# A change to a kernel

A Trainium2 kernel in Tile. Each change is traced through the code before it is run; then its result is given, and at the end why.

## The inputs

From the reference program:

~~~python
kernel_name = 'mk_adj_preln_d2_adj_512_122af1'
def setup_inputs(seed: int = 0):
    np.random.seed(seed)
    _w = jnp.asarray
    def _rec_inputs():
        import jax
        import jax.numpy as jnp
        _gk = jax.random.key(seed)
        x = -0.0002928 + 1 * jax.random.normal(jax.random.fold_in(_gk, 1), (3327, 512), jnp.float32)
        _a = jax.random.bernoulli(jax.random.fold_in(_gk, 2), 0.00480914, (3327, 3327))
        _a = jnp.logical_or(_a, jnp.swapaxes(_a, -1, -2))
        _a = jnp.logical_or(_a, jnp.eye(3327, dtype=bool))
        _af = _a.astype(jnp.float32)
        _af = _af * jax.random.uniform(jax.random.fold_in(_gk, 3), (3327, 3327), jnp.float32, 0.05, 5.41998)
        adj = _af
        return x, adj
    x, adj = _rec_inputs()
    def _L0_gnn_setup():
        import jax, jax.numpy as jnp
        import numpy as np
        N = 8192
        D = 512
        key = jax.random.key(seed)
        ks = jax.random.split(key, 6)
        s = 1.0 / np.sqrt(D)
        return {'x': jax.random.normal(ks[0], (N, D), jnp.float32), 'spatial_encoding': jax.random.normal(ks[1], (N, N), jnp.float32), 'edge_encoding': jax.random.normal(ks[2], (N, N), jnp.float32), 'Wq': jax.random.normal(ks[3], (D, D), jnp.float32) * s, 'bq': jnp.zeros((D,), jnp.float32), 'Wk': jax.random.normal(ks[4], (D, D), jnp.float32) * s, 'bk': jnp.zeros((D,), jnp.float32), 'Wv': jax.random.normal(ks[5], (D, D), jnp.float32) * s, 'bv': jnp.zeros((D,), jnp.float32)}
    _L0_gnn_all = _L0_gnn_setup()
    _L0_gnn_in = {k: v for k, v in _L0_gnn_all.items() if k in ('Wq', 'bq', 'Wk', 'bk', 'Wv', 'bv', )}
    del _L0_gnn_all
    def _L1_gnn_setup():
        import jax, jax.numpy as jnp
        import numpy as np
        N = 4096
        D_IN = 512
        D_OUT = 512
        key = jax.random.key(seed)
        k1, k2, k3 = jax.random.split(key, 3)
        X = jax.random.normal(k1, (N, D_IN), dtype=jnp.float32)
        A = jax.random.uniform(k2, (N, N), dtype=jnp.float32)
        W = jax.random.normal(k3, (D_OUT, D_IN), dtype=jnp.float32) * (1.0 / np.sqrt(D_IN))
        return {'X': X, 'A': A, 'W': W}
    _L1_gnn_all = _L1_gnn_setup()
    _L1_gnn_in = {k: v for k, v in _L1_gnn_all.items() if k in ('W', )}
    del _L1_gnn_all
    return {
        "x": x,
        "adj": adj,
        "L0_gnn_Wq": _L0_gnn_in["Wq"],
        "L0_gnn_bq": _L0_gnn_in["bq"],
        "L0_gnn_Wk": _L0_gnn_in["Wk"],
        "L0_gnn_bk": _L0_gnn_in["bk"],
        "L0_gnn_Wv": _L0_gnn_in["Wv"],
        "L0_gnn_bv": _L0_gnn_in["bv"],
        "L1_gnn_W": _L1_gnn_in["W"],
    }
~~~

## The kernel

This version passes the check below. Parts that the changes do not touch are left out, as marked.

~~~python
import itertools
import math
from contextlib import ExitStack, contextmanager
import concourse.bass as bass
import concourse.tile as tile
from concourse import mybir
from concourse.masks import make_identity
from concourse._compat import with_exitstack
F32 = mybir.dt.float32
AF = mybir.ActivationFunctionType
ALU = mybir.AluOpType
AX = mybir.AxisListType
P = 128
# ... lines 14 to 17 left out
ORDER = ("p5", "p1", "p6", "p7", "p2", "p3", "p4")
B_OF = {"p1": "B11", "p2": "B21", "p3": "B22", "p4": "T4", "p5": "T1", "p6": "T2", "p7": "T3"}
A_OF = {"p1": "A11", "p2": "A12", "p3": "S4", "p4": "A22", "p5": "S1", "p6": "S2", "p7": "S3"}
SUMS = ("S3", "S1", "S2", "S4")
HALF = 13
PAIRS = 6
STRIPS = (0, 14)
HT = (7, 6)
H = tuple(n * P for n in HT)
Q = tuple(n * P // 2 for n in HT)
ROW = tuple(STRIPS[s] + y * HT[s] + k for y in range(2) for s in range(2) for k in range(HT[s]))
@with_exitstack
def graph_layers_kernel(
# ... lines 31 to 39 left out
    w1T: bass.AP,
    out: bass.AP,
    bad: bass.AP,
):
    nc = tc.nc
    N = out.shape[0]
    NP, D = x.shape
    DC = D // P
    NT = NP // P
    scale = 1.0 / math.sqrt(D)
    E = D // 2
# ... lines 51 to 56 left out
    arena = ctx.enter_context(tc.tile_pool(name="arena", bufs=1))
    banks = ctx.enter_context(tc.tile_pool(name="banks", bufs=1, space=bass.MemoryType.PSUM))
    def large(k, shape, name):
        return arena.tile(shape, F32, name=name, tag=f"large{k}")
    def mid(k, shape, name):
        return arena.tile(shape, F32, name=name, tag=f"mid{k}")
    def half(k, shape, name):
        return arena.tile(shape, F32, name=name, tag=f"half{k}")
    def bank(k, name):
        return banks.tile([P, BW], F32, name=name, tag=f"bank{k}")
    def ring(*slots):
        turn = itertools.cycle(slots)
        def take(shape, name):
            kind, k = next(turn)
            return kind(k, shape, name)
        return take
    @contextmanager
    def in_order(*engines):
        traced = nc.cur_bb.bb.instructions
        before = traced[-1]
        yield
        begin = next(k for k in reversed(range(len(traced))) if traced[k] is before) + 1
        last = {}
        for ins in traced[begin:]:
            if ins.engine in engines:
                if ins.engine in last:
                    tc.add_manual_dep(ins, last[ins.engine].name,
                                      mybir.DependencyInfo(mybir.DependencyClass.NoSync, mybir.DependencyReason.DATA),
                                      reason="in_order")
                last[ins.engine] = ins
    const = ctx.enter_context(tc.tile_pool(name="const", bufs=1))
    dram = ctx.enter_context(tc.tile_pool(name="dram", bufs=1, space=bass.MemoryType.DRAM))
    small = ctx.enter_context(tc.tile_pool(name="small", bufs=4))
    ident = const.tile([P, P], F32, name="ident")
    make_identity(nc, ident)
    mhalf = const.tile([P, 1], F32, name="mhalf")
    nc.vector.memset(mhalf, -0.5)
    ones = const.tile([P, 1], F32, name="ones")
    nc.vector.memset(ones, 1.0)
    pad = const.tile([P, 1], F32, name="pad")
    nc.vector.memset(pad, 0.0)
    if N < NP:
        nc.gpsimd.affine_select(pad, pad, pattern=[[0, 1]], compare_op=ALU.is_gt, fill=-1000.0,
                                base=N - (NT - 1) * P, channel_multiplier=-1)
    padding = const.tile([P, 1], F32, name="padding")
    nc.vector.tensor_scalar(padding, pad, -1e-3, None, op0=ALU.mult)
    bq_sb = const.tile([P, DC], F32, name="bq_sb")
    tot = const.tile([P, NT], F32, name="tot")
    E_AT = {"A12": 0, "A22": 1, "A11": 2, "S1": 3, "S3": 4, "S2": 5, "S4": 6}
    qd = dram.tile([P, DC, NP], F32, name="qd")
    pd = [[dram.tile([P, len(E_AT), H[s]], F32, name=f"p{s}_{t}") for t in range(HALF)] for s in range(2)]
    sumd = [[dram.tile([P, len(SUMS), H[s]], F32, name=f"sum{s}_{t}") for t in range(HALF)] for s in range(2)]
    totd = dram.tile([1, NP], F32, name="totd")
    x1d = [dram.tile([P, D], F32, name=f"x1d{i}") for i in range(NT)]
    rowd = [[dram.tile([P, D], F32, name=f"row{g}_{i}") for i in range(NT)] for g in range(3)]
    t2d = [[dram.tile([P, 4, P], F32, name=f"t2{g}_{t}") for t in range(PAIRS + 1)] for g in range(3)]
    def four_sums(o, g):
# ... lines 114 to 121 stand in the diff
    def diagonal(a, r0, c0):
        lo, hi = max(r0, c0), min(r0 + P, c0 + a.shape[-1])
        return (slice(lo - c0, hi - c0), ident[:, lo - r0 : hi - r0]) if lo < hi else None
    def norm(src):
        st = small.tile([P, 6], F32, name="st")
        nc.vector.bn_stats(st, src)
        mv = small.tile([P, 2], F32, name="mv")
        nc.vector.bn_aggr(mv, st)
        ve = small.tile([P, 1], F32, name="ve")
        nc.vector.tensor_scalar(ve, mv[:, 1:2], EPS, None, op0=ALU.add)
        rstd = small.tile([P, 1], F32, name="rstd")
        nc.gpsimd.tensor_tensor(rstd, ve, mhalf, op=ALU.pow)
        def bias():
            nb = small.tile([P, 1], F32, name="nb")
            nc.vector.scalar_tensor_tensor(nb, mv[:, 0:1], -1.0, rstd, op0=ALU.mult, op1=ALU.mult)
# ... lines 137 to 140 left out
    A = {"m1": 0, "p2": 1, "p4": 2, "p5": 3, "p6": 4, "p7": 5, "p3": 6}
    B = {"m1": 0, "p2": 2, "p3": 3, "p5": 4, "p6": 5, "p7": 6, "p4": 7}
    hp = [large(k, [P, 7, 2, n * P], f"hp{k}") for k, (_, n) in enumerate(PACKS)]
    def h_of(t, product, c):
        k = next(k for k, (a, n) in enumerate(PACKS) if a <= t < a + n)
        o = (t - PACKS[k][0]) * P
        return hp[k][:, A[product], c, o : o + P]
    def psum_ring(*ks):
        turn = itertools.cycle(ks)
        return lambda name: bank(next(turn), name)
    x_bank, y_bank, z_bank, tp_bank = psum_ring(0, 1), psum_ring(2, 3), psum_ring(4, 5), psum_ring(6, 7)
    class Chain:
        before = None
        def __init__(self, product, first, more, last):
            X, Y, Z = x_bank("X"), y_bank("Y"), z_bank("Z")
            product(Y, "m1", True)
            first(0, Y, -1)
            product(Z, "p5", True)
            first(3, Z, -1)
            product(X, "p2", True)
            more(0, X)
            product(Y, "p6", False)
            first(1, Y, -1)
            Chain.finish()
            product(Z, "p3", False)
            more(1, Z)
            product(Y, "p7", False)
            more(3, Y)
            def rest():
                product(Y, "p4", False)
                first(2, Y, 1)
                last()
            Chain.before = rest
        @staticmethod
        def finish():
# ... lines 176 to 182 stand in the diff
        queue.dma_start(xt, x[ROW[i] * P : (ROW[i] + 1) * P])
        return xt
    order = [(k, t + y * HALF) for k in TURN for t in range(PACKS[k][0], sum(PACKS[k])) for y in range(2)]
    def blocks(slots, name):
        return [b[:, k] for b in (half(j, [P, 2, 2, E], name) for j in slots) for k in range(2)]
    w_q, w_k = ([half(k, [P, 2, D], name) for k in slots] for name, slots in (("wq", (0, 1)), ("wk", (2, 3))))
    first = {}
    for c in range(DC):
        for w, src, queue in ((w_q, wq, nc.sync), (w_k, wk, nc.scalar)):
            queue.dma_start(w[c // 2][:, c % 2], src[c * P : (c + 1) * P])
        if c > 0:
            for (_, i), queue in zip(order[2 * c - 2 : 2 * c], (nc.sync, nc.scalar)):
                first[i] = load_x(i, queue)
    nc.sync.dma_start(bq_sb, bq)
    M = blocks(range(4, 8), "M")
    u = const.tile([P, DC], F32, name="u")
    zero = half(12, [P, P], "zero")
    nc.vector.memset(zero, 0.0)
    idle = bank(5, "idle")
    for _ in range(8):
        nc.tensor.matmul(idle[:, :P], zero, zero, start=True, stop=True)
    ps = [bank(k, "mm") for k in range(DC)]
    for c in range(DC):
        for r in range(DC):
            nc.tensor.matmul(ps[r], w_q[c // 2][:, c % 2, r * P : (r + 1) * P], w_k[c // 2][:, c % 2],
# ... lines 208 to 217 stand in the diff
            xt = first.pop(i) if i in first else load_x(i)
            rstd, bias = norm(xt)
            ht = n_ring([P, D], "ht")
            nc.scalar.activation(ht, xt, AF.Relu, bias=bias(), scale=rstd)
            nc.gpsimd.dma_start(rowd[0][ROW[i]], ht)
            pt = tp_bank("tp").rearrange("p (c e) -> p c e", c=DC)
            for c in range(DC):
                nc.tensor.transpose(pt[:, c], ht[:, c * P : (c + 1) * P], ident)
            w = slice((i % HALF - a) * P, (i % HALF - a + 1) * P)
# ... lines 227 to 234 left out
    def project_q(k):
        a, n = PACKS[k]
        w = n * P
        qs = [half(8 + j, [P, 2, BW], "qs") for j in range(4)]
        def chain(o):
            def product(ps, name, start):
                for c in range(2):
                    nc.tensor.matmul(ps[:, :w], M[B[name]][:, c, o * P : (o + 1) * P], hp[k][:, A[name], c],
                                     start=start and c == 0, stop=c == 1, skip_group_check=True)
            def first(j, ps, sign):
                d = 2 * (j % 2) + o
                nc.scalar.activation(qs[j][:, o, :w], ps[:, :w], AF.Identity, bias=u[:, d : d + 1], scale=float(sign))
            def more(j, ps):
                nc.vector.tensor_add(qs[j][:, o, :w], qs[j][:, o, :w], ps[:, :w])
            def last():
                if o == 1:
                    for j in range(4):
                        y, z = divmod(j, 2)
                        i = ROW[y * HALF + a] * P
                        nc.gpsimd.dma_start(qd[:, 2 * z : 2 * z + 2, i : i + w], qs[j][:, :, :w])
            Chain(product, first, more, last)
        for o in range(2):
            chain(o)
    h_transposed(TURN[0])
    pu = bank(4, "pu")
# ... lines 260 to 263 left out
    nc.vector.tensor_scalar(u, pu[:, :DC], scale, None, op0=ALU.mult)
    for k, then in itertools.zip_longest(TURN, TURN[1:]):
        if then is not None:
# ... lines 267 to 269 left out
    g_rings = ring(*((mid, k) for k in range(4))), ring(*((mid, k) for k in range(4, 8)))
    o_ring = ring((mid, 8), (mid, 9))
    e_ring = ring((mid, 10), (mid, 11))
    acc_ring = ring((mid, 13), (mid, 14))
    q_slots = ((0, 14, 1, 2, 3, 4, 5, 6), (7, 14, 8, 9, 10, 11, 12, 13))
    def queries(n):
        s, q = groups[n]
        wd = Q[s]
        qt = [half(k, [P, 2, Q[0]], "qt")[:, :, :wd] for k in q_slots[n % 2][:4]]
# ... lines 279 to 283 left out
    def more_queries(n, qt):
        wd = Q[groups[n][0]]
        qt += [half(k, [P, 2, Q[0]], "qt")[:, :, :wd] for k in q_slots[n % 2][4:]]
        for _ in four_differences(qt):
            yield
        nc.scalar.mul(qt[0], qt[0], -1.0)
        yield
    def adjacency(s, q, t):
        wd, c = Q[s], q * Q[s]
        g = [take([P, 2, Q[0]], f"g{k}")[:, :, :wd] for k, take in enumerate(g_rings)]
        for k in range(2):
            r0, c0 = ROW[k * HALF + t] * P, STRIPS[s] * P
# ... lines 296 to 298 left out
    class Pair:
        def __init__(self, n, t):
            self.n, self.t = n, t
            self.s, self.q = groups[n]
            self.wd, self.c = Q[self.s], self.q * Q[self.s]
            self.g = adjacency(self.s, self.q, t)
        def to(self, dst):
            return dst[self.s][self.t][:, :, self.c : self.c + self.wd]
        def sum_of_adjacency(self, m):
# ... lines 308 to 313 left out
            for k, y in parts:
                d = diagonal(o, ROW[k * HALF + t] * P, STRIPS[s] * P + y * H[s] + self.c)
                if d:
                    nc.vector.tensor_add(o[:, d[0]], o[:, d[0]], d[1])
            if m == 1:
                nc.gpsimd.dma_start(self.to(sumd)[:, 0:2], self.o)
        def multiply(self, qt):
            wd, g = self.wd, self.g
            a = [g[0][:, 0], g[0][:, 1], g[1][:, 0], g[1][:, 1]]
            def product(ps, name, start):
                for k in range(2):
                    nc.tensor.matmul(ps[:, :wd], h_of(self.t, name, k), qt[B[name]][:, k], start=start and k == 0,
                                     stop=k == 1, skip_group_check=True)
            def first(n, ps, sign):
                nc.vector.scalar_tensor_tensor(a[n], a[n], 2.0, ps[:, :wd], op0=ALU.mult,
                                               op1=ALU.add if sign > 0 else ALU.subtract)
                if n == 2:
                    nc.scalar.activation(g[1], g[1], AF.Exp, **({"bias": pad} if self.t == HALF - 1 else {}))
                    nc.gpsimd.dma_start(self.to(pd)[:, 0:2], g[1])
                beside[{0: 0, 3: 1, 1: 3, 2: 4}[n]]()
            def more(n, ps):
                nc.vector.tensor_add(a[n], a[n], ps[:, :wd])
                if n == 1:
                    nc.scalar.activation(g[0], g[0], AF.Exp)
                beside[{0: 2, 1: 5, 3: 6}[n]]()
            Chain(product, first, more, lambda: None)
# ... lines 340 to 353 left out
        def gather(self, m):
            if self.t == 0 and m == 0:
                Pair.acc = acc_ring([P, 2, Q[0]], "acc")[:, :, : self.wd]
            acc, new = Pair.acc, self.last if m else self.g[0][:, 1]
            if self.t == 0:
                nc.scalar.copy(acc[:, m], new)
            else:
                nc.vector.tensor_add(acc[:, m], acc[:, m], new)
# ... lines 362 to 374 left out
    fours = mid(12, [P, 2, Q[0]], "s4")
    steps = [(n, t) for n in range(len(groups)) for t in range(HALF)]
    def fetch(k):
        if k < len(steps):
            pairs[k] = Pair(*steps[k])
    def beside_of(k):
        def on(j, what, *args):
            if 0 <= j < len(steps):
                getattr(pairs[j], what)(*args)
        def difference():
            if k < len(steps) and steps[k][1] >= 6:
                next(more_of, None)
        return (
# ... lines 388 to 391 left out
            lambda: (on(k - 2, "total", 0), difference()),
# ... lines 393 to 396 left out
    for _ in more_queries(0, coming):
# ... lines 398 to 403 left out
    with in_order(*(e.engine for e in (nc.vector, nc.tensor, nc.gpsimd, nc.sync))):
        for k, (n, t) in enumerate(steps):
# ... lines 406 to 412 left out
            pairs[k].multiply(qt)
        k = len(steps)
        beside = beside_of(k)
        for what in beside[:2]:
            what()
        Chain.finish()
        for what in (*beside[5:], *beside_of(k + 1)[:2]):
            what()
    def totals():
        for m in range(2):
            pairs[len(steps_of_scores) - 1].total(m, bank(ROLE["p8"], "tot"))
        nc.sync.dma_start(tot, totd[0].rearrange("(i p) -> p i", p=P))
    steps_of_scores = steps
    ROLE = {"p1": 0, "p6": 2, "p7": 4, "p5": 6, "p2": 7, "p3": 1, "p4": 5, "p8": 3}
    def seven():
        return {r: bank(ROLE[r], r) for r in ("p6", "p7", "p5", "p2", "p3", "p4", "p1")}
    verdict = []
    def judge():
        if N < NP:
            other = small.tile([P, 1], F32, name="other")
            nc.vector.tensor_sub(other, tot[:, NT - 2 : NT - 1], tot[:, NT - 1 :])
            nc.vector.scalar_tensor_tensor(tot[:, NT - 1 :], other, padding, tot[:, NT - 1 :], op0=ALU.mult, op1=ALU.add)
        within = small.tile([P, NT], F32, name="within")
        nc.vector.tensor_scalar(within, tot, SMALL, None, op0=ALU.is_ge)
        good = small.tile([P, NT], F32, name="good")
        nc.vector.scalar_tensor_tensor(good, tot, LARGE, within, op0=ALU.is_le, op1=ALU.mult)
# ... lines 439 to 441 left out
        ps = bank(ROLE["p8"], "p8")
        nc.tensor.matmul(ps[:1, :NT], ones, good, start=True, stop=True)
        for k in range(2):
            nc.tensor.transpose(ps[:1, (k + 1) * P : (k + 2) * P], most[:, k : k + 1], ident)
        verdict.append(ps)
    def judged():
        ps, one = verdict[0], small.tile([1, 4], F32, name="one")
        nc.vector.reduce_sum(one[:, 0:1], ps[:1, :NT], axis=AX.X)
        nc.vector.tensor_reduce(one[:, 1:2], ps[:1, P : 2 * P], axis=AX.X, op=ALU.max)
        nc.vector.tensor_reduce(one[:, 2:3], ps[:1, 2 * P : 3 * P], axis=AX.X, op=ALU.min)
        nc.vector.scalar_tensor_tensor(one[:, 3:4], one[:, 2:3], RATIO, one[:, 1:2], op0=ALU.mult, op1=ALU.is_ge)
        nc.vector.scalar_tensor_tensor(one[:, 3:4], one[:, 0:1], NT * P - 0.5, one[:, 3:4], op0=ALU.is_ge, op1=ALU.mult)
        nc.vector.tensor_scalar(bad, one[:, 3:4], 0.5, None, op0=ALU.is_lt)
    sd = const.tile([P, NT], F32, name="sd")
    rs = const.tile([P, NT], F32, name="rs")
    def weights(src):
        w = [half(k, [P, 2, D], "w") for k in (12, 13)]
        for c in range(DC):
            nc.sync.dma_start(w[c // 2][:, c % 2], src[c * P : (c + 1) * P])
        return [w[c // 2][:, c % 2] for c in range(DC)]
    mh = const.tile([P, NT], F32, name="mh")
    nc.vector.memset(mh, -0.5)
    dg = const.tile([P, NT], F32, name="dg")
    bvs = []
    def prepare():
        wv_w1.append(weights(wvT))
        bvs.append(half(11, [P, D], "bv_sb"))
        nc.sync.dma_start(bvs[0], bass.AP(tensor=bv.tensor, offset=bv.offset, ap=[[0, P], [1, D]]))
        LD = adjT.shape[1]
        with nc.allow_non_contiguous_dma(reason="the diagonal, once"):
            nc.sync.dma_start(dg, bass.AP(tensor=adjT.tensor, offset=adjT.offset, ap=[[LD + 1, P], [P * (LD + 1), NT]]))
    def prepared():
# ... lines 474 to 482 stand in the diff
            n = PACKS[k][1]
            parts[k] = large(k, [P, n, 4, Q[0]], f"part{k}")
        return parts[k][:, j]
    def turns(*views):
        turn = itertools.cycle(views)
        return lambda: view(*next(turn))
    a_ring = turns((0, 0), (0, 1), (0, 2), (0, 3), (1, 0))
    o_ring3 = turns((1, 1), (1, 2), (2, 0))
    b_ring = ring(*((half, k) for k in (0, 1, 2, 3, 8, 9, 10)))
    r_ring = ring(*((half, k) for k in (4, 5, 6, 7)))
    cts = {}
    def set_up():
        free = [view(k, j)[:, 2 * m : 2 * m + 2] for k, j in ((2, 2), (3, 0), (3, 1), (3, 2)) for m in range(2)]
        free = [f.rearrange("p a w -> p (a w)") for f in free] + [mid(k, [P, H[0]], f"ct{k}") for k in range(10)]
        for s in range(2):
            cts[s] = [[free.pop()[:, : H[s]] for d in range(DC)] for y in range(2)]
        cts["to"] = [free.pop() for k in range(2)]
    spare = [(mid, k) for k in range(10, 15)]
    job_ring = ring(*spare[2:], (half, 14))
# ... lines 502 to 508 stand in the diff
    out_last = ring((half, 12), (half, 13), *spare[2:], (half, 14))
    def left(g, s, what, t):
        js = [HALF - 1] if t is None else [t, t + PAIRS]
        a = a_ring().rearrange("p a w -> p (a w)")[:, : len(js) * H[s]].rearrange("p (k w) -> p k w", k=len(js))
        diagonals = []
        for k, j in enumerate(js):
            if g == 0:
                nc.sync.dma_start(a[:, k], pd[s][j][:, E_AT[what], :])
                continue
            if what in SUMS:
                nc.sync.dma_start(a[:, k], sumd[s][j][:, SUMS.index(what), :])
                continue
            y, z = int(what[1]) - 1, int(what[2]) - 1
            r0, c0 = ROW[z * HALF + j] * P, STRIPS[s] * P + y * H[s]
            nc.sync.dma_start(a[:, k], adjT[r0 : r0 + P, c0 : c0 + H[s]])
            d = diagonal(a[:, k], r0, c0)
            if d:
                diagonals.append((a[:, k, d[0]], d[1]))
        return a.rearrange("p k (y w) -> p k y w", y=2), diagonals
    class Right:
        def __init__(self, g, r, t):
            self.g, self.r = g, r
            self.its = (HALF - 1,) if t is None else (t, t + PAIRS)
            self.n = len(self.its)
            self.t2 = t2d[g][PAIRS if t is None else t]
        def rows(self, dst, h, z):
            for k, i in enumerate(self.its):
                src = rowd[self.g][ROW[h * HALF + i]]
                nc.sync.dma_start(dst[:, k], src if z is None else src[:, z * E : (z + 1) * E])
        def load(self):
# ... lines 539 to 541 left out
            if r in ("p5", "p6"):
                self.two = r_ring([P, 2, D], "rows")[:, :n]
                self.rows(self.two, 0, None)
            if r in ("p7", "p4"):
                self.one = r_ring([P, 2, E], "rows")[:, :n]
                if r == "p7":
                    self.rows(self.one, 1, 1)
                else:
                    nc.sync.dma_start(self.one, self.t2[:, 0 : 2 * n].rearrange("p (k z) e -> p k (z e)", k=n))
            if r != "p5":
                self.rows(self.own, *{"p1": (0, 0), "p6": (1, 1), "p7": (0, 1), "p2": (1, 0), "p3": (1, 1), "p4": (1, 0)}[r])
        def make(self):
            own, r = self.own, self.r
            if r == "p5":
                nc.vector.tensor_sub(own, self.two[:, :, 0:E], self.two[:, :, E:D])
            if r == "p6":
                nc.vector.tensor_add(own, own, self.two[:, :, 0:E])
                nc.vector.tensor_sub(own, own, self.two[:, :, E:D])
                nc.gpsimd.dma_start(self.t2[:, 0 : 2 * self.n], self.b[:, 0 : 2 * self.n])
            if r in ("p7", "p4"):
                nc.vector.tensor_sub(own, own, self.one)
            if self.n == 2:
                for _ in four_differences([self.b[:, k] for k in range(8)]):
                    pass
    class Step:
        def __init__(self, g, r, s, t, right):
            self.g, self.r, self.s, self.t, self.right = g, r, s, t, right
        def load(self):
            self.a, self.diagonals = left(self.g, self.s, A_OF[self.r], self.t)
        def sums(self):
            for a, d in self.diagonals:
                nc.vector.tensor_add(a, a, d)
            if self.t is None:
                return
            self.o = o_ring3()[:, :, : Q[self.s]]
            four_sums(self.o, self.a.rearrange("p k y w -> p (k y) w"))
        def multiply(self, ps):
            a, b, w = self.a, self.right.b, Q[self.s]
            if self.t is None:
                for k, (y, z) in enumerate(((0, 0), (0, 1), (1, 0), (1, 1))):
                    yield nc.tensor.matmul(ps[("p2", "p3", "p4", "p8")[k]][:, :w], b[:, z], a[:, 0, y],
                                           start=k == 3, stop=True)
                return
            o, first = self.o, [("p1", 0, a[:, 0, 0])]
            seven = [("p6", 5, o[:, 2]), ("p7", 6, o[:, 0]), ("p5", 4, o[:, 1]),
                     ("p2", 2, a[:, 1, 0]), ("p3", 3, o[:, 3]), ("p4", 7, a[:, 1, 1])]
            for r, i, m in seven + first if self.t == 0 else first + seven:
                yield nc.tensor.matmul(ps[r][:, :w], b[:, i], m, start=self.t == 0,
                                       stop=self.t == PAIRS - 1 and r in ("p1", "p5", "p6", "p7"))
    flags = []
    class Gather:
        def __init__(self, r, s, last):
            ct, hw, qw = cts[s], H[s], Q[s]
            def region(y, z):
                return [ct[y][2 * z + k] for k in range(2)]
            self.r, self.last, self.place = r, last, {"p5": (1, 1), "p1": (0, 0)}.get(r)
            self.to = region(*self.place) if self.place else [cts["to"][k][:, :hw] for k in range(2)]
            self.width = qw
            self.spots = ((0, slice(0, qw)), (1, slice(0, qw)), (0, slice(qw, hw)), (1, slice(qw, hw)))
            self.regions = [region(y, z) for y in range(2) for z in range(2)]
        def parts(self, of):
            return [of[k][:, w] for k, w in self.spots]
        def first(self, ps):
            p = {k: ps[k][:, : self.width] for k in ("p1", "p6", "p7", "p5")}
            c11, c12, c21, c22 = self.parts(self.to)
            nc.scalar.copy(c11, p["p1"])
            nc.vector.tensor_sub(c22, p["p6"], c11)
            nc.vector.tensor_add(c21, c22, p["p7"])
            nc.vector.tensor_sub(c12, c22, p["p5"])
            nc.vector.tensor_sub(c22, c21, p["p5"])
            if self.last:
                for o, c, op in zip(self.parts(self.regions[2]), (c11, c12, c21, c22), (ALU.add, ALU.subtract, ALU.add, ALU.add)):
                    nc.vector.tensor_tensor(o, o, c, op=op)
        def rest(self, ps):
            p = {k: ps[k][:, : self.width] for k in ("p2", "p3", "p4", "p8")}
            if self.last:
                flags.append(nc.values_load(bad, min_val=0, max_val=1))
                for o, k in zip(self.parts(self.regions[2]), p):
                    nc.vector.tensor_add(o, o, p[k])
                return
            c11, c12, c21, c22 = self.parts(self.to)
            nc.vector.tensor_add(c11, c11, p["p2"])
            nc.vector.tensor_sub(c12, p["p3"], c12)
            nc.vector.tensor_add(c21, c21, p["p4"])
            nc.vector.tensor_add(c22, c22, p["p8"])
        def settle(self):
            r11, r12, r21, r22 = self.regions
            for k, to in enumerate(self.to):
                if self.r == "p6":
                    nc.vector.tensor_sub(r12[k], to, r11[k])
                elif self.r == "p7":
                    nc.vector.tensor_add(r21[k], to, r12[k])
                    nc.vector.tensor_sub(r12[k], r22[k], r12[k])
                    nc.vector.tensor_sub(r22[k], r21[k], r22[k])
                elif not self.place and not self.last:
                    t = {"p2": r11, "p3": r12, "p4": r21}[self.r]
                    nc.vector.tensor_add(t[k], t[k], to)
    def where(i):
        s = int(i >= STRIPS[1])
        return (s, *divmod(i - STRIPS[s], HT[s]))
    class Job:
        def __init__(self, k, s, j):
            self.k, self.s, self.j = k, s, j
        def load(self):
            s, j, w = self.s, self.j, H[self.s]
            self.a, self.b = (job_ring([P, H[0]], "job")[:, :w] for _ in range(2))
            r0, c0 = ROW[self.k * HALF + j] * P, STRIPS[s] * P
# ... lines 649 to 656 left out
    def times_weights(i, w):
        s, y, k = where(i)
        ps = bank(ROLE["p8"], "p8")
        for d in range(DC):
            nc.tensor.matmul(ps, cts[s][y][d][:, k * P : (k + 1) * P], w[d], start=d == 0, stop=d == DC - 1)
        return ps
    xts = {}
    def attend_load(i):
        xts[i] = next(x_slots)()
        nc.scalar.dma_start(xts[i], x[i * P : (i + 1) * P])
    def attend(i):
        xt, ps = xts[i], times_weights(i, wv_w1[0])
        nc.vector.scalar_tensor_tensor(xt, ps, rs[:, i : i + 1], xt, op0=ALU.mult, op1=ALU.add)
        nc.vector.tensor_add(xt, xt, bvs[0])
        nc.gpsimd.dma_start(x1d[i], xt)
        normed[i] = norm(xt)
    def attended(i):
        h1 = h_ring([P, D], "h1")
# ... lines 675 to 685 stand in the diff
        xrs[i] = xr_ring([P, D], "xr")
        nc.scalar.dma_start(xrs[i][:, c0:c1], x1d[i][:, c0:c1])
    def last_load(i):
        xr = xr_last([P, 2, E], "xr")
        for k in range(2):
            xrs[i + k] = xr[:, k]
            nc.scalar.dma_start(xr[:, k], x1d[i + k][:, 0:E])
    def finish(i, z=(0, 1), spot=None, queue=nc.gpsimd):
        s, y, k = where(i)
        n = min(P, N - i * P)
        c0, c1 = z[0] * E, (z[-1] + 1) * E
        xr = xrs[i]
        pt = bank(ROLE["p8"] if spot is None else spot, "pt")
        for d in range(c0 // P, c1 // P):
            nc.tensor.transpose(pt[:, d * P : (d + 1) * P], cts[s][y][d][:, k * P : (k + 1) * P], ident)
        o = (out_ring if spot is None else out_last)([P, D], "r")
        nc.scalar.activation(o[:, c0:c1], pt[:, c0:c1], AF.Relu, scale=sd[:, i : i + 1])
        nc.vector.tensor_add(o[:, c0:c1], o[:, c0:c1], xr[:, c0:c1])
        store(out[i * P : i * P + n, c0:c1], o[:n, c0:c1], n, queue)
    every = (*range(PAIRS), None)
    rights = {(g, r, t): Right(g, r, t) for g in range(3) for r in ORDER for t in every}
    steps = [Step(g, r, s, t, rights[g, r, t]) for g in range(3) for r in ORDER for s in range(2) for t in every]
# ... lines 708 to 713 stand in the diff
    for g in range(3):
        for n, r in enumerate(ORDER):
            for t, e in enumerate(every):
                k = number_of(g, n, 0, t)
                rh = rights[g, r, e]
                for what, when in ((rh.load, k - 5), (rh.make, k - 3)):
                    if when < 0:
                        early.append(what)
                    else:
                        at(when, what)
    jobs = [Job(k, s, j) for k in range(2) for s in range(2) for j in range(HALF)]
    k0, k1 = number_of(0, 0, 1, 0), number_of(1, 5, 0, 0) - 4
    for n, job in enumerate(jobs):
        k = k0 + n * (k1 - k0) // len(jobs)
        at(k, job.load)
        at(k + 2, job.make)
    def rows(g, k, i, *z):
        if g == 0:
# ... lines 732 to 749 stand in the diff
        (6, 0, 0): (4,), (6, 0, 1): (5,), (6, 0, 2): (6, 17), (6, 0, 3): (14, 18), (6, 0, 4): (15, 19), (6, 0, 5): (16,),
        (6, 1, 2): (7, 8), (6, 1, 3): (9, 10), (6, 1, 4): (11, 12), (6, 1, 5): (None, 13),
    }.items():
        for i, when in zip(its, (between, within)):
            if i is not None:
                k = number_of(2, n, s, t)
                at(k - 1, finish_load, i)
                when.setdefault(k, []).append((finish, (i,)))
    for t, i in enumerate(range(20, NT)):
        rows(2, number_of(2, 4, 0, t), i, (1,))
    for n, i in enumerate(range(20, NT, 2)):
# ... lines 761 to 767 stand in the diff
        what()
    for k in range(2):
        steps[k].sums()
    banks_of, gathers = {}, {}
    def run(k):
        step = steps[k]
        if k + 3 < len(steps):
            steps[k + 3].load()
        if step.t == 0:
            banks_of.update(seven())
        if not cts:
            set_up()
        if step.t is None:
            banks_of["p8"] = bank(ROLE["p1"], "p8")
        t, sums = step.t, steps[k + 2].sums if k + 2 < len(steps) else tuple
# ... lines 783 to 802 stand in the diff
        for n, i in enumerate(range(20, NT)):
            finish(i, (0,), (0, 2, 4, 6, 7, 1)[n], (nc.gpsimd, nc.sync)[n % 2])
    return flags[0]
@with_exitstack
def general_kernel(
    ctx: ExitStack,
    tc: tile.TileContext,
    x: bass.AP,
    adj: bass.AP,
# ... lines 812 to 817 left out
    w1T: bass.AP,
    out: bass.AP,
):
    nc = tc.nc
    N, D = x.shape
    DC = D // P
    NT = (N + P - 1) // P
    NB = (N + BW - 1) // BW
    TB = BW // P
    scale = 1.0 / math.sqrt(D)
    def rows(i):
        return min(P, N - i * P)
    def width(b):
        return min(BW, N - b * BW)
    def tiles_of(b):
        return range(b * TB, min(NT, (b + 1) * TB))
# ... lines 834 to 842 left out
    const = ctx.enter_context(tc.tile_pool(name="const", bufs=1))
    held = ctx.enter_context(tc.tile_pool(name="held", bufs=1))
    work = ctx.enter_context(tc.tile_pool(name="work", bufs=2))
    psum = ctx.enter_context(tc.tile_pool(name="psum", bufs=2, space=bass.MemoryType.PSUM))
    dram = ctx.enter_context(tc.tile_pool(name="dram", bufs=1, space=bass.MemoryType.DRAM))
    ident = const.tile([P, P], F32, name="ident")
    make_identity(nc, ident)
    mhalf = const.tile([P, 1], F32, name="mhalf")
    nc.vector.memset(mhalf, -0.5)
    bq_sb = const.tile([P, DC], F32, name="bq_sb")
# ... lines 853 to 855 left out
    def h1(i):
        b, t = divmod(i, TB)
        return qh[b][: rows(i), :, t * P : (t + 1) * P]
    x1d = [dram.tile([rows(i), D], F32, name=f"x1d{i}") for i in range(NT)]
    def layernorm(dst, src, n):
# ... lines 861 to 865 left out
        nc.vector.tensor_scalar(ve[:n], mv[:n, 1:2], EPS, None, op0=ALU.add)
        rstd = work.tile([P, 1], F32, name="rstd")
        nc.gpsimd.tensor_tensor(rstd[:n], ve[:n], mhalf[:n], op=ALU.pow)
        nc.vector.tensor_scalar(dst, src, mv[:n, 0:1], rstd[:n], op0=ALU.subtract, op1=ALU.mult)
    with tc.tile_pool(name="kv", bufs=1) as kv:
        hT = [kv.tile([P, DC, width(b)], F32, name=f"hT{b}") for b in range(NB)]
        v = [kv.tile([P, D], F32, name=f"v{i}") for i in range(NT)]
        with tc.tile_pool(name="proj", bufs=1) as proj:
            def load_x(i):
                xt = proj.tile([P, D], F32, name="xt", bufs=4)
                load(xt, x[i * P : i * P + rows(i)], rows(i))
                return xt
            first = [load_x(i) for i in tiles_of(0)]
# ... lines 879 to 886 left out
            M = proj.tile([P, DC, D], F32, name="M")
            u = proj.tile([P, DC], F32, name="u")
            def merged():
                for r in range(DC):
# ... lines 891 to 894 left out
                    nc.scalar.copy(M[:, r, :], ps)
# ... lines 896 to 901 left out
            def h_transposed(b):
                for i in tiles_of(b):
                    n, t = rows(i), i % TB
                    xt = first[i] if b == 0 else load_x(i)
# ... lines 906 to 935 left out
        S = {}
        def scores(i):
# ... lines 938 to 958 left out
            sums = work.tile([P, NB], F32, name="sums")
# ... lines 960 to 982 left out
        def attend(i):
            n = rows(i)
            _, xt, rs = S[i]
# ... lines 986 to 1006 left out
    with tc.tile_pool(name="conv", bufs=1) as conv:
        w1 = conv.tile([P, DC, D], F32, name="w1")
        nc.sync.dma_start(w1, w1T.rearrange("(c p) o -> p c o", p=P))
        ts = [conv.tile([P, D], F32, name=f"ts{i}") for i in range(NT)]
        dg = [conv.tile([P, 1], F32, name=f"dg{i}") for i in range(NT)]
        sd = [conv.tile([P, 1], F32, name=f"sd{i}") for i in range(NT)]
# ... lines 1013 to 1026 left out
        def temp(b, axt):
            for i in tiles_of(b):
                n, t = rows(i), i % TB
                ps = psum.tile([P, D], F32, name="av")
                for d in range(DC):
                    nc.tensor.matmul(ps[:n], axt[:, d, t * P : t * P + n], w1[:, d, :],
                                     start=d == 0, stop=d == DC - 1)
                nc.vector.tensor_scalar(ts[i][:n], ps[:n], sd[i][:n], None, op0=ALU.mult)
        waiting = None
        for b in range(NB):
            wd = width(b)
            acc = [psum.tile([P, BW], F32, name="mm", bufs=4) for _ in range(DC)]
            for j in range(NT):
# ... lines 1040 to 1044 left out
                if j == 1 and waiting:
                    temp(*waiting)
# ... lines 1047 to 1051 left out
        for b in range(NB):
            its = tiles_of(b)
# ... lines 1054 to 1059 left out
            for j in range(NT):
# ... lines 1061 to 1066 left out
                if j == 1 and waiting:
                    temp(*waiting)
# ... lines 1069 to 1075 left out
def kernel(x, adj, L0_gnn_Wq, L0_gnn_bq, L0_gnn_Wk, L0_gnn_bk, L0_gnn_Wv, L0_gnn_bv, L1_gnn_W):
# ... lines 1077 to 1087 left out
    def turned(a):
# ... lines 1089 to 1103 left out
    args, arrays = [], {}
    for name, a in ins.items():
        arrays[f"in_{name}_dram"] = a
        args.append(nc.dram_tensor(f"in_{name}_dram", a.shape, mybir.dt.from_np(a.dtype), kind="ExternalInput").ap())
    out = nc.dram_tensor("out_dram", x.shape, F32, kind="ExternalOutput").ap()
    with tile.TileContext(nc) as tc:
        with tc.tile_pool(name="flag", bufs=1) as flag:
# ... lines 1111 to 1116 left out
~~~

## The check

Each version is built for the chip and then run in the instruction-level simulator with its race detector on. The run must end, and the outputs must be finite and agree with the reference within bounds. A version can fail by a data race, a semaphore race, a deadlock, NaN or inf, wrong values, a read of memory that it has not written, or a refusal by the build. The simulator fills memory that was never written with NaN and refuses most reads of bytes that still belong to an earlier tile. Tile gives a tile its slot at its first write; tiles of one tag take their slots in the order in which the code first writes them, while other ready work may be reordered; a deadlock over slots is found when the kernel is built.

## Change 1, to the kernel above

~~~diff
--- before.py
+++ after.py
@@ -114,8 +114,9 @@
         nc.vector.tensor_add(o[:, 0:2], g[:, 0:4:3], g[:, 1:2].to_broadcast([P, 2, g.shape[-1]]))
         nc.vector.tensor_add(o[:, 2], o[:, 1], g[:, 0])
         nc.vector.tensor_add(o[:, 3], o[:, 2], g[:, 2])
-    def four_differences(b):
-        yield nc.vector.tensor_sub(b[4], b[0], b[1])
+    def four_differences(b, first=0):
+        if first == 0:
+            yield nc.vector.tensor_sub(b[4], b[0], b[1])
         yield nc.vector.tensor_add(b[5], b[3], b[4])
         yield nc.vector.tensor_sub(b[6], b[1], b[3])
         yield nc.vector.tensor_sub(b[7], b[2], b[5])
@@ -176,7 +177,7 @@
             if Chain.before:
                 Chain.before()
             Chain.before = None
-    x_ring = ring(*((mid, k) for k in range(10, 15)), (half, 13), (half, 14))
+    x_ring = ring(*((mid, k) for k in range(6, 15)), (half, 13), (half, 14))
     n_ring = ring(*((mid, k) for k in range(4)))
     def load_x(i, queue=nc.sync):
         xt = x_ring([P, D], "xt")
@@ -208,10 +209,11 @@
                              start=c == 0, stop=c == DC - 1)
     for r in range(DC):
         for z in range(2):
-            nc.scalar.mul(M[2 * (r // 2) + z][:, r % 2], ps[r][:, z * E : (z + 1) * E], scale)
-    for _ in four_differences(M):
+            turned = -scale if r < 2 and z == 0 else scale
+            nc.scalar.mul(M[2 * (r // 2) + z][:, r % 2], ps[r][:, z * E : (z + 1) * E], turned)
+    nc.vector.scalar_tensor_tensor(M[4], M[0], -1.0, M[1], op0=ALU.mult, op1=ALU.subtract)
+    for _ in four_differences(M, 1):
         pass
-    nc.scalar.mul(M[0], M[0], -1.0)
     def h_transposed(k):
         a, n = PACKS[k]
         for _, i in (o for o in order if o[0] == k):
@@ -474,9 +476,24 @@
         nc.vector.reciprocal(rs, tot)
         nc.vector.tensor_scalar(dg, dg, 1.0, None, op0=ALU.add)
         nc.gpsimd.tensor_tensor(sd, dg, mh, op=ALU.pow)
+        nc.scalar.mul(nsd, sd, -1.0)
     wv_w1 = []
+    W, differences = [], []
     def other_weights():
-        wv_w1.append(weights(w1T))
+        b = [half(j, [P, 2, 2, E], "w1")[:, k] for j in (11, 12, 13) for k in range(2)]
+        b[1:1] = [mid(10, [P, 2, E], "w1")]
+        b.append(mid(11, [P, 2, E], "w1"))
+        W.extend(b)
+        for z in range(2):
+            for y in range(2):
+                block = w1T[z * E : (z + 1) * E, y * E : (y + 1) * E]
+                nc.sync.dma_start(W[2 * z + y], block.rearrange("(c p) e -> p c e", p=P))
+        differences.append(four_differences(W))
+    def difference():
+        next(differences[0])
+    def turn_sign():
+        nc.scalar.mul(W[0], W[0], -1.0)
+    nsd = const.tile([P, NT], F32, name="nsd")
     parts = {}
     def view(k, j):
         if k not in parts:
@@ -502,7 +519,8 @@
     x_slots = [lambda k=k: view(2, 1).rearrange("p a w -> p (a w)")[:, k * D : (k + 1) * D] for k in range(3)]
     x_slots = itertools.cycle([*x_slots, lambda: mid(10, [P, D], "xt")])
     h_ring = ring((mid, 11))
-    ts_ring = ring(*spare[:3])
+    ts_slots = [lambda k=k: view(2, 1).rearrange("p a w -> p (a w)")[:, k * D : (k + 1) * D] for k in range(3)]
+    ts_slots = itertools.cycle([*ts_slots, *(lambda k=k: mid(k, [P, D], "ts") for k in range(12, 15))])
     xr_ring = ring(*spare[:3], (half, 14))
     out_ring = ring((half, 12), (half, 13), *spare[3:])
     xr_last = ring(*((half, k) for k in (4, 5, 6)))
@@ -675,11 +693,39 @@
         nc.scalar.activation(h1, xts[i], AF.Relu, bias=normed[i][1](), scale=normed[i][0])
         nc.gpsimd.dma_start(rowd[1][i], h1)
     normed = {}
-    def temp(i):
-        ps = times_weights(i, wv_w1[1])
-        ts = ts_ring([P, D], "ts")
-        nc.scalar.mul(ts, ps, sd[:, i : i + 1])
-        nc.gpsimd.dma_start(rowd[2][i], ts)
+    PARTS = (("p2", 1, True, 0, 1), ("m1", 0, True, 0, -1), ("p5", 1, False, 3, -1), ("p6", 0, False, 1, -1),
+             ("p3", 1, False, 1, 1), ("p7", 0, False, 3, 1), ("p4", 0, False, 2, 1))
+    AFTER = ((0, 0), (0, 2), (0, 4), (0, 6), (1, 1), (1, 3), (1, 5))
+    class Temp:
+        def __init__(self, *its):
+            self.its = its
+        def sums(self):
+            a11, a12, a21, a22 = self.blocks = [
+                [cts[s][y][2 * z + c][:, k * P : (k + 1) * P] for c in range(2)]
+                for s, y, k in map(where, self.its) for z in range(2)
+            ]
+            self.o = half(14, [P, 4, 2, P], "rows")
+            for k, x, y in ((1, a21, a22), (2, None, a11), (3, None, a12), (0, a11, a21)):
+                for c in range(2):
+                    nc.vector.tensor_add(self.o[:, k, c], self.o[:, {2: 1, 3: 2}[k], c] if x is None else x[c], y[c])
+        def product(self, j):
+            name, h, new, n, sign = PARTS[j]
+            if j == 0:
+                self.ps = bank(ROLE["p8"], "pw").rearrange("p (k e) -> p k e", k=2)
+                self.to = [next(ts_slots)() for _ in self.its]
+            left, ps = {"m1": 0, "p2": 1, "p4": 3}.get(name), self.ps[:, h]
+            for c in range(2):
+                a = self.o[:, {"p7": 0, "p5": 1, "p6": 2, "p3": 3}[name], c] if left is None else self.blocks[left][c]
+                nc.tensor.matmul(ps, a, W[B[name]][:, c], start=new and c == 0, stop=c == 1, skip_group_check=True)
+            i = self.its[n // 2]
+            to, by = self.to[n // 2][:, n % 2 * E : (n % 2 + 1) * E], (sd if sign > 0 else nsd)[:, i : i + 1]
+            if name in ("p2", "p5", "p6", "p4"):
+                nc.scalar.mul(to, ps, by)
+            else:
+                nc.vector.scalar_tensor_tensor(to, ps, by, to, op0=ALU.mult, op1=ALU.add)
+            if j == len(PARTS) - 1:
+                for i, ts in zip(self.its, self.to):
+                    nc.gpsimd.dma_start(rowd[2][i], ts)
     xrs = {}
     def finish_load(i, z=(0, 1)):
         c0, c1 = z[0] * E, (z[-1] + 1) * E
@@ -708,6 +754,7 @@
     between = {}
     def number_of(g, r, s, t):
         return ((g * len(ORDER) + r) * 2 + s) * len(every) + t
+    last_of = {}
     def at(k, what, *args):
         between.setdefault(k, []).append((what, args))
     early = []
@@ -732,18 +779,25 @@
             at(k - 2, attend_load, i)
             at(k, attend, i)
             at(k + 1, attended, i)
-        elif g == 1:
-            at(k, temp, i)
         else:
             at(k - 1, finish_load, i, *z)
             at(k, finish, i, *z)
-    for g in range(2):
-        k = number_of(g, 5, 1, 2)
-        for i in ROW:
-            if steps[k].t is None:
-                k += 1
-            rows(g, k, i)
+    k = number_of(0, 5, 1, 2)
+    for i in ROW:
+        if steps[k].t is None:
             k += 1
+        rows(0, k, i)
+        k += 1
+    inserted = {}
+    k = number_of(1, 5, 1, 2)
+    for n in range(0, NT, 2):
+        if steps[k].t is None:
+            k += 1
+        w = Temp(*ROW[n : n + 2])
+        last_of[k - 1] = w.sums
+        for j, (later, m) in enumerate(AFTER):
+            inserted.setdefault((k + later, m), []).append((w, j))
+        k += 2
     within = {}
     for (n, s, t), its in {
         (5, 1, 2): (0,), (5, 1, 3): (1,), (5, 1, 4): (2,), (5, 1, 5): (3,),
@@ -761,7 +815,11 @@
         at(number_of(2, 6, 1, 2) + n, last_load, i)
     for k, what in ((1, totals), (2, prepare), (6, prepared), (8, judge), (9, judged)):
         at(k, what)
-    at(number_of(1, 1, 0, 4), other_weights)
+    k = number_of(1, 4, 0, 0)
+    at(k, other_weights)
+    for n in range(4):
+        at(k + 3 + n, difference)
+    at(k + 8, turn_sign)
     for k in range(3):
         steps[k].load()
     for what in early:
@@ -783,20 +841,28 @@
         if t == PAIRS - 1:
             gathers[step.r, step.s] = Gather(step.r, step.s, k == len(steps) - 2)
         gatherer = gathers.get((step.r, step.s))
-        for j, _ in enumerate(step.multiply(banks_of)):
-            if j == 3 and t == PAIRS - 1 and gatherer.last:
+        weighs = any((k, j) in inserted for j in range(7))
+        for j, _ in enumerate(itertools.chain((None,), step.multiply(banks_of))):
+            for w, n in inserted.get((k, j), ()):
+                w.product(n)
+            if j == 4 and t == PAIRS - 1 and gatherer.last:
                 gatherer.first(banks_of)
-            for what, args in within.get(k, ()) if j == 3 else ():
+            for what, args in within.get(k, ()) if j == 4 else ():
                 what(*args)
+            if weighs and j == 2:
+                sums()
         if t is None:
             gatherer.rest(banks_of)
-        sums()
+        if not weighs:
+            sums()
         if t == PAIRS - 1 and not gatherer.last:
             gatherer.first(banks_of)
         if t is None:
             gatherer.settle()
         for what, args in between.get(k, ()):
             what(*args)
+        if k in last_of:
+            last_of[k]()
     with in_order(*(e.engine for e in (nc.vector, nc.tensor, nc.gpsimd, nc.scalar, nc.sync))):
         for k in range(len(steps)):
             run(k)
~~~

### Trace

1. The hunks, in order.
 - `four_differences` gains `first=0` and skips its first subtraction when `first` is 1.
 - `x_ring` grows to mids 6–14 plus halves 13, 14.
 - `M[0]` is scaled by `-scale` at evacuation, and `M[4]` comes from one `scalar_tensor_tensor`.
 - `nsd` [P, NT] is new and is written in `prepared`.
 - `other_weights` builds eight [P, 2, E] blocks `W` in halves 11–13 and mids 10, 11.
 - `ts_slots` takes three thirds of `view(2, 1)` and mids 12–14.
 - `temp` becomes `Temp`: half 14 for sums, bank 3 for products.
 - `last_of` and `inserted` are new dictionaries.
 - Scheduling loops: temps go in pairs, and the weight load moves to step `number_of(1, 4, 0, 0)`.
 - `run` prepends a `None` to the matmul generator, shifts 3 to 4, and moves `sums()` on some steps.

2. M. `turned` is negative for r = 0, 1 with z = 0, which are exactly the two halves of `M[0]`. `M[4]` = (−M0)(−1) − M1 = M0 − M1, the former value. The remaining three lines use b[1], b[2], b[3], b[4], b[5], never b[0]. The final `M[0]` equals the old negated one. Calls without `first` keep all four lines.

3. `x_ring`. Mids 6–9 are next taken by `g_rings` (4–7) and `o_ring` (8, 9), and `n_ring` holds 0–3. Tags are first written in code order, so the adjacency tiles wait for the x tiles to be released. Lines 227–234, 260–263 and 267–269 are left out. [P, D] is 2048 B in a 3584 B slot.

4. W layout. `b` starts as [11a, 11b, 12a, 12b, 13a, 13b]; inserting mid 10 at index 1 and appending mid 11 gives eight entries. DMAs fill W0..W3 = B11, B12, B21, B22, with `block` rearranged to [P, 2, 256], matching. `other_weights` runs at step 154, the four `difference` calls at 157–160, `turn_sign` at 162. Each `next` emits one line, so W4..W7 are complete at 160. W0 is read by the W4 line before its sign turns.
 Are halves 11–13 and mids 10, 11 still live? `attend` runs from step 79 to 108 and `attended` ends at 109; `wv` weights, `bv_sb`, `xt` and `h1` all end there. `xr_ring` next takes mids 10, 11 around step 251 by the printed lines, past the last temp. No overlap.

5. Pair steps. `k` starts at 177 (t = 2): 177, 179, then 181 is a None step, so 182, 184, 186; 189, 191, 193; 196, 198, 200; 203, 205. That is 13 pairs for 26 tiles. Neither k nor k+1 is a None step, so both have seven matmuls, and j runs 0..7. `AFTER` asks for j ≤ 6. All seven products are emitted.

6. Half 14. Jobs end with load at 160 and make at 162; the first `sums` comes at 176. [P, 4, 2, P] is 4096 B, as [P, 2, D] is. The pair at 177 ends its last product at (178, 5), and the next `sums` follows at the end of 178. Its vector write waits for those matmuls, which precede it in program order, so `in_order` forms no cycle.

7. Do the temps read `cts` after it is final and before group 2 overwrites it? Positions 0–6 are s=0, y=0; p3 of s=0 settles at 174, and sums begin at 176. Position 7 (s=1) is summed at 183; its p3 settles at 181. Position 13 (s=0, y=1) is summed at 190; p4 settles at 188. Position 20 is summed at 199; p4 settles at 195. Group 2's first overwrite is p5, s=0 at step 201 into `cts[0][1]`; positions 18, 19 run at 198–199. For s=1 it is 208, and the last pair ends at 206. The mixed pairs 6, 7 and 12, 13 are covered by `where` per tile.

8. `rowd[2]` readers. Right p5, t = 0 reads positions 0 and 6 at 191; position 6 is stored at 185. The None one reads position 12 at 197, stored at 192. h = 1 rows are first read at about 219.

9. Algebra. o1 = a21+a22, o2 = o1+a11, o3 = o2+a12, o0 = a11+a21. W4 = B11−B12, W5 = B22+W4, W6 = B12−B22, W7 = B21−W5. This is Winograd with the first row of A negated: c11 = p2 − m1; c12 = p5 + p3 − (m1+p6); c21 = m1+p6+p7+p4; c22 = m1+p6+p7 − p5. `PARTS` gives n=0: +p2, −m1; n=3: −p5, then + (m1+p6+p7); n=1: −(m1+p6), then + (p5+p3); n=2: + (m1+p6+p7+p4). All four agree, provided the bank holds those sums.

10. Does it? p2 starts in half 1, then m1 with `start` in half 0. p5 then enters half 1 with `new` False, on top of p2's data. The Trainium skill's PSUM page says a first matmul clears the written-bits of the whole 2 KiB bank in the quadrants it writes, data staying. m1 writes all 128 partitions, so half 1's bits are clear: p5's c = 0 overwrites, c = 1 adds. Half 0's bits stay set, and p6, p7, p4 add there; p3 adds onto p5. A `start` on p5 would have broken p6; False is what the sums need. Other roles use banks 0, 1, 2, 4–7; nothing else touches bank 3 between these products.

11. Is a read of one half concurrent with a matmul into the other? Both halves belong to one tile, and Tile serialises two engines on one bank within a tensor. So p2's `scalar.mul` precedes m1, and so on. The first write of each `to` half (p2, p5, p6, p4) is a `scalar.mul`; the read-modify lines (m1, p3, p7) come after it for the same n. Their operands are one PSUM input, one SBUF input and a [P, 1] scalar, legal on the vector engine.

12. `ts_slots`. `view(2, 1)` holds 1792 floats, 1536 used; otherwise only the x slots took it, to 109. Mids 12–14 are free of jobs after 162. A reused third is ordered by tracked access after its DMA store.

13. `run`. j = 4 is again after four matmuls: p1, p6, p7, p5 for `first`. None steps still reach j = 4. Moved `sums()` writes the `o_ring3` slot of step k+2; the slot's earlier reader is step k−1 or older. Its `a` was loaded in run(k−1).

14. Space. large 13·7168 = 93184, mid 15·3584 = 53760, half 15·4096 = 61440: 208384 B. The printed constants and small tiles, each rounded up to 32 B, add about 3500 with `nsd` at 128: near 211900 of about 212800. Lines 439–441 add little; the total including unseen tiles cannot be closed exactly, but growth is at most 640 B.

15. Weighing. No ordering, slot or sign fault was found. The riskiest new access is p5 accumulating into half 1 without a start flag; m1's `start=new and c == 0` in the same bank closes it. The remaining doubt is the thin space margin and how the bit clearing is modelled. The forecast is that this version passes.

Verdict before the run: it passes the check (chance of passing: 87 in 100).

### Result

The version deadlocked.

~~~text
DeadlockException: Deadlock detected!
Tile w1_7434 (needed by I-7443, InstDMACopy from kernel.py::490) is waiting for a slot of tag 'half11' of pool 'arena' (bufs=1); all of that tag's slots are held by w1_7433.
If the tiles on a line above must be live at the same time, raise bufs= for their tag or give some of them another tag.
  line 1175, in kernel: with tile.TileContext(nc) as tc:
~~~

## Trying a fix

The message says that the DMA I-7443 of line 490 needs the slot of tag `half11` for `w1_7434`, while `w1_7433` holds the only one. In `other_weights` the call `half(j, [P, 2, 2, E], "w1")` stands inside the loop over `k`, so each of halves 11, 12 and 13 gets two tiles, one per `k`, six in all. After the insertion `W[0]` is a view of the first half 11 tile and `W[2]` of the second. `W[0]` is read by `turn_sign` at step 162 and by `m1` of every later pair, but `W[2]` must be loaded before those, so the first tile cannot be released in time. Change 1 added this line; step 4 counted its views as halves of one tile. A repair can allocate one tile per tag and take both views from it, as `blocks` does. That mends halves 12 and 13 too, within the same space.

~~~diff
--- before.py
+++ after.py
@@ -481,5 +481,5 @@
     W, differences = [], []
     def other_weights():
-        b = [half(j, [P, 2, 2, E], "w1")[:, k] for j in (11, 12, 13) for k in range(2)]
+        b = [w[:, k] for w in [half(j, [P, 2, 2, E], "w1") for j in (11, 12, 13)] for k in range(2)]
         b[1:1] = [mid(10, [P, 2, E], "w1")]
         b.append(mid(11, [P, 2, E], "w1"))
~~~

Three tiles of 4096 B now give six disjoint views, in the same order as before, so the block algebra stays as traced and no tag is asked for twice. Earlier tenants of halves 11 to 13 end by step 109, and the next ones come after the last pair. Slot sizes do not grow. The remaining risk is a fault that the build stopped short of: the split bank's accumulation, the half 14 reuse or the thin space margin. Passing is likely. Chance of passing: 88 in 100.

The patched version passed the check.

The pass confirms that one tile per tag removes the deadlock; the patched version was not run on a chip. The patch cures the fault and gives up nothing of the change. For `turn_sign`, the cause's "must be loaded before those" rests on `in_order`. `m1` follows `p2` in the tensor order, and `p2` reads `W[2]`. `turn_sign` follows, in the scalar order, the `nc.scalar.copy` of step 159, whose matmuls read blocks that were loaded behind the DMA into `W[2]` in the sync order.

## Why change 1 failed

The rule comes from the code and the message: a tag in `arena` has `bufs=1`, and every `half(...)` call makes a new tile of that tag, which must wait until the last use of the tile before it. Before the change, `weights` made one tile for each of halves 12 and 13, and only then sliced it with `w[c // 2][:, c % 2]`.

On a chip. The build stops while the instructions are being ordered, so no program exists and nothing reaches a chip.

The trace in hindsight. Step 4 went wrong. It wrote "`b` starts as [11a, 11b, 12a, 12b, 13a, 13b]" and asked only whether the earlier users of halves 11–13 were finished, never whether the new views compete with one another.

The printed code showed the difference. `blocks` is `[b[:, k] for b in (half(j, [P, 2, 2, E], name) for j in slots) for k in range(2)]`, where `half` runs once per slot. The changed line puts `half(j, ...)` in the element expression, which is evaluated once per `(j, k)`.

Step 15's "No ordering, slot or sign fault was found" rests on that count, and its named riskiest access, `p5` without a start flag, was not where the version failed. The step and pair numbers recounted (154, 177 to 205, stores at 185 and 192, `p5` at 201) agree with the code. The bank reasoning of step 10 follows the Trainium skill's PSUM page, and the pass of the patched version, which contains those products, agrees with it.

To carry over. When a change builds several views in a comprehension or a loop, count how often the allocating call itself runs, and compare the tiles per tag that must live together with that tag's `bufs`.
